# A change to a kernel

A Trainium2 kernel in raw Bass. Each change is traced through the code before it is run; then its result is given, and at the end why.

## The inputs

The reference program's inputs, by name, type and shape:

~~~text
x: float32 [4, 512, 512]
fside_BxS2xS2_0: float32 [4, 512, 512]
ctx_1024: float32 [4, 512, 256]
L0_attn_q_weight: float32 [512, 512]
L0_attn_k_weight: float32 [512, 512]
L0_attn_v_weight: float32 [512, 512]
L0_attn_o_weight: float32 [512, 512]
L0_attn_q_bias: float32 [512]
L0_attn_k_bias: float32 [512]
L0_attn_v_bias: float32 [512]
L0_attn_o_bias: float32 [512]
L0_ffn_router_w: float32 [8, 512]
L0_ffn_w1: float32 [2048, 512]
L0_ffn_b1: float32 [2048]
L0_ffn_w2: float32 [512, 2048]
L0_ffn_b2: float32 [512]
~~~

## The kernel

This version passes the check below. Parts that the changes do not touch are left out, as marked.

~~~python
from contextlib import ExitStack
import concourse.bass as bass
from concourse import mybir
F32, BF16, F16, U32 = mybir.dt.float32, mybir.dt.bfloat16, mybir.dt.float16, mybir.dt.uint32
ALU, ACT, AX = mybir.AluOpType, mybir.ActivationFunctionType, mybir.AxisListType
RMAX = bass.bass_isa.ReduceOp.max
P = 128
B, S, D = 4, 512, 512
T = B * S
NT = T // P
CT = D // P
HEADS, DH = 32, 16
CHUNK = 64
NC = T // CHUNK
GH = 4
NG = HEADS // GH
NI = B * NG
KB = S // P
# ... lines 19 to 32 left out
RING = 4
MROW = 48
Q_PARTS = (0, 0, 1)
K_PARTS = (0, 1, 0)
LOW = 64
ROW_UNIT = 2.0 ** 12
QK_TOP = 2.0 ** 12
QK_BOUND = 1400.0 * QMAX
class Own:
    def __init__(self, eng, sem):
        self.eng, self.sem, self.n = eng, sem, 0
    def __call__(self, ins):
        self.n += 1
        ins.then_inc(self.sem, 1)
        self.eng.wait_ge(self.sem, self.n)
def decoder_kernel(nc, x, fside, ctxw, wq, wk, wv, wo, wt, brows, router, w1, b1, w2, b2, out):
    ctx = ExitStack()
    with ctx:
        def sb(name, shape, dt=F32):
            return ctx.enter_context(nc.sbuf_tensor(name, shape, dt))
        def sem(name):
            return ctx.enter_context(nc.semaphore(name))
        def dram(name, shape, dt=F32):
            return nc.dram_tensor(name, shape, dt, kind="Internal").ap()
        slab = [sb(f"slab{i}", [P, 8192]) for i in range(5)]
        WB = sb("WB", [P, 4, CT, D], BF16)
        X = slab[0][:, :].rearrange("p (t d) -> p t d", d=D)
# ... lines 60 to 66 stand in the diff
        WI = slab[4][:, 4096:6144].bitcast(BF16).rearrange("p (r o d) -> p r o d", r=2, o=CT)
        WTMP = slab[4][:, 6144:8192].rearrange("p (o d) -> p o d", o=CT)
        V = slab[4][:, :].rearrange("p (b g k c) -> p b g k c", b=B, g=NG, k=KB)
        DGI = slab[2][:, 5120:7168].rearrange("p (m d) -> p m d", d=D)
        DGS = slab[2][:, 4096:5120].rearrange("p (m d) -> p m d", d=D)
        SWI = slab[3][:, 6144:7680].rearrange("p (m d) -> p m d", d=D)
        CBP = slab[3][:, 0:768].bitcast(BF16).rearrange("p (m d) -> p m d", d=D)
        DGO, SWIO = slab[4][:, 4352:4864], slab[4][:, 4864:5376]
        CBPO = slab[4][:, 4096:4352].bitcast(BF16)
        QP = slab[2][:, 4096:6144].bitcast(F16).rearrange("p (r h q) -> p r h q", r=RING, h=2)
        KP = slab[2][:, 6144:8192].bitcast(F16).rearrange("p (r h q) -> p r h q", r=RING, h=2)
        PROB = slab[3][:, :].rearrange("p (k h q) -> p k h q", k=KB, h=GH)
        CTX = slab[1][:, :].rearrange("p (g q) -> p g q", q=S)
        H2 = slab[1][:, :].rearrange("p (t d) -> p t d", d=D)
        DIN = (D, FFH)
        def tiles(n, lo, width, dt=F32):
            a = slab[n][:, lo:lo + (width * 4 if dt == F32 else width * 2)]
            a = a if dt == F32 else a.bitcast(dt)
            return a.rearrange("p (t d) -> p t d", t=4)
        def turned(n, lo, w):
            return slab[n][:, lo:lo + w * 2].bitcast(BF16).rearrange("p (i t) -> p i t", i=w // P)
        LSTEPS = 2 * B
        wbf = WB[:, :, :, :].rearrange("p a b c -> p (a b c)").bitcast(F32)
        def chain(n):
            return n % 2
# ... lines 92 to 126 left out
        EARLY = NI - RING
        ROWS_A = (B - 1) * NG * GH
# ... lines 129 to 131 left out
        identf, ones = sb("identf", [P, P]), sb("ones", [P, P])
# ... lines 133 to 135 left out
        VST = HB[:, 2:4].rearrange("p r (k h c) -> p r k h c", k=KB, h=GH)
        stats = sb("stats", [P, NT, 6])
        mv = sb("mv", [P, NT, 2])
        ve, rstd, half = sb("ve", [P, NT]), sb("rstd", [P, NT]), sb("half", [P, NT])
        sw, swi, wamax = sb("sw", [P, 4, CT]), sb("swi", [P, 4, CT]), sb("wamax", [P, CT])
        brow = sb("brow", [4, D])
        hot = sb("hot", [P, S], BF16)
# ... lines 143 to 146 left out
        s0col = sb("s0col", [P, NT])
# ... lines 148 to 150 left out
        NM = SWV[:, 144:144 + 16 * RING].rearrange("p (r n) -> p r n", r=RING)
# ... lines 152 to 200 left out
        LGT = route(S)
# ... lines 202 to 213 left out
        PS = ctx.enter_context(nc.psum_tensor("PS", [P, 8, 512], F32))
        WTRB = PS[:, 4:6, :].rearrange("p a b -> p (a b)").bitcast(BF16).rearrange("p (i o) -> p i o", i=CT)
        QKS = [dram(f"{n}_split", [3, NI, 2 * DH, 2, S], F16) for n in "qk"]
# ... lines 217 to 219 left out
        DEN = dram("denominators", [NI * GH, S])
        BCN = B * CT * (S // CHUNK)
        def bc(ap):
            return ap.unsqueeze(2).broadcast_to([P, ap.shape[1], CHUNK])
# ... lines 224 to 230 left out
        PASSES = ("bias", "scale", "round", "back")
# ... lines 232 to 239 left out
        dve_own, pool_own = sem("dve_own"), sem("pool_own")
# ... lines 241 to 250 left out
        qk_mm, qk_scaled, qk_h, qk_l = (sem(n) for n in ("qk_mm", "qk_scaled", "qk_h", "qk_l"))
        bound_ready, bounds_ready, scale_ready, kp_ready, identh_ready = (
            sem(n) for n in ("bound_ready", "bounds_ready", "scale_ready", "kp_ready", "identh_ready"))
        split_out = [sem(f"split_out{r}") for r in range(3)]
        v_mm, v_scaled = sem("v_mm"), sem("v_scaled")
        qk_in = [sem(f"qk_in{r}") for r in range(RING)]
# ... lines 257 to 267 left out
        l_xabs, l_wabs, l_h2, l_max, l_maxt, l_ratio, l_root, l_roots, l_row, l_xs, l_scale, l_xscaled, l_scaled, l_xq, l_wq, l_qt, l_rowt, l_out = (
            sem("l_" + n) for n in ("xabs", "wabs", "h2", "max", "maxt", "ratio", "root", "roots", "row", "xs", "scale", "xscaled", "scaled", "xq", "wq", "qt",
# ... lines 270 to 283 left out
        def steps(eng, body):
            for i in range(RING):
                body(i, i)
            with eng.Fori(1, NI // RING - 1) as n:
                for r in range(RING):
                    body(n * RING + r, r)
            for i in range(NI - RING, NI):
                body(i, i % RING)
        ORDER = [(0, 0), (1, 0), (0, 1), (1, 1), (2, 0), (2, 1), (3, 0), (3, 1)]
        DONE = {k: ORDER.index((k, 1)) for k in range(KB)}
# ... lines 294 to 307 left out
        def qk_banks(u):
            return 2 * (u % 2)
# ... lines 310 to 313 left out
        def early_pairs(u):
            first = sum(PAIRS_AT[:u])
            return list(enumerate(EARLY_PAIRS))[first:first + PAIRS_AT[u]]
        def exists(j):
            return not isinstance(j, int) or 0 <= j < NI
# ... lines 319 to 323 left out
        def wait(eng, semaphore, value):
            if not isinstance(value, int) or value > 0:
# ... lines 326 to 328 left out
        def _(sp):
            weights = (wq, wk, wv, wo)
            def load_w(m):
                sp.dma_start(WR[:, m % 2], weights[m].rearrange("(o p) d -> p o d", p=P)).then_inc(w_in[m], 16)
            def load_x(b):
                sp.dma_start(X[:, 4 * b:4 * b + 4], x[b].rearrange("(t p) d -> p t d", p=P)).then_inc(x_in[b], 16)
# ... lines 335 to 340 left out
            sp.dma_start(brow[:, :], brows).then_inc(b_in, 16)
            for m in (2, 3):
                sp.wait_ge(wi_ready, m - 1)
                load_w(m)
            for m in range(4):
                sp.dma_start(WT3[:, m] if m < 3 else WOT[:, :, :], wt[m].rearrange("(i p) o -> p i o", p=P)).then_inc(wt_in, 16)
            def load_qk(i, r):
                for a in range(2):
                    for m, dst in enumerate((QP, KP)):
                        src = QKS[m][:, bass.ds(i, 1), DH * a:DH * a + DH].rearrange("s i j h q -> j (s i) (h q)")
                        sp.dma_start(dst[LOW * a:LOW * a + MROW, r].rearrange("p h q -> p (h q)"),
                                     src).then_inc(qk_in[r], 16)
            def store_split(u):
                sp.wait_ge(qk_l, u + 1)
                half, m, o = u // 8, u % 2, u % 8 // 2
                for slot, part in enumerate((Q_PARTS, K_PARTS)[m]):
                    sp.dma_start(QKS[m][slot].rearrange("(b g) x h q -> (g x h) b q", b=B)[P * o:P * o + P, 2 * half:2 * half + 2],
                                 SPLIT[:, u % 3, part].rearrange("p (b q) -> p b q", b=2)).then_inc(split_out[u % 3], 16)
            def send_maxima(j, r):
                wait(sp, mt_copied, j + 1)
                for a in range(2):
                    sp.dma_start(QP[LOW * a + MROW:LOW * a + MROW + 2, r % RING].rearrange("c h (t q) -> c (h t) q", t=4),
                                 MT[16 * a:16 * a + 16, r % 2]).then_inc(mrow_in[r % 2], 16)
            for u in range(NT):
                store_split(u)
# ... lines 366 to 377 stand in the diff
            for r in range(3):
                sp.wait_ge(split_out[r], 48 * len(range(r, NT, 3)))
            def send_context(i, r):
                sp.wait_ge(cx_copied, i + 1)
                g = (i - r % 2) // 2 if isinstance(i, int) else (i - r % 2) * S
                for h in range(GH):
                    p0 = 64 * (r % 2) + DH * h
                    dst = CTX[p0:p0 + DH, g] if isinstance(i, int) else slab[1][p0:p0 + DH, bass.ds((i - r % 2) * (S // 2), S)]
                    sp.dma_start(dst, CXS[32 * h:32 * h + DH, r % 2]).then_inc(cx_out[r % 2], 16)
                sp.dma_start(DEN[bass.ds(i * GH, GH)], CXS[DH:P:32, r % 2]).then_inc(cx_out[r % 2], 16)
            def body(i, r):
                if exists(i + 3):
                    wait(sp, st_ready, 16 * i)
                    load_qk(i + 3, (r + 3) % RING)
                if exists(i + 1):
                    send_maxima(i + 1, r + 1)
                if not (isinstance(i, int) and i == 0):
                    send_context(i - 1, (r - 1) % RING)
                if isinstance(i, int) and i == EARLY:
                    sp.dma_start(DENS[0:ROWS_A], DEN[0:ROWS_A]).then_inc(den_in[0], 16)
            steps(sp, body)
            send_context(NI - 1, RING - 1)
            for c in cx_out:
                sp.wait_ge(c, 5 * 16 * (NI // 2))
            sp.dma_start(DENS[ROWS_A:P], DEN[ROWS_A:P]).then_inc(den_in[1], 16)
            sp.wait_ge(pv_done, KB * NI)
            for n in range(LSTEPS):
                if n >= 4:
                    sp.wait_ge(l_wq, n - 3)
                src = (fside, ctxw)[layer(n)][batch(n)]
                sp.dma_start(LW[chain(n)][layer(n)], src.rearrange("(o p) d -> p o d", p=P)).then_inc(lw_in[n % 4], 16)
            sp.wait_ge(l_wmax, LSTEPS)
            sp.dma_start(RWRAW[0:E], router).then_inc(rw_in, 16)
            sp.dma_start(b1col[:, :], b1.rearrange("(j p) -> p j", p=P), allow_slow_non_contiguous=True).then_inc(b12_in, 16)
            sp.dma_start(b2row, b2.unsqueeze(0).broadcast_to([P, D])).then_inc(b12_in, 16)
            sp.wait_ge(x2_done, 3)
            sp.dma_start(WRAW1, w1.rearrange("(c p) f -> p c f", p=P)).then_inc(w1_in, 16)
            for k, b in enumerate((0, 2, 1, 3)):
                sp.wait_ge(x2_done, k + 1)
                sp.dma_start(out[b].rearrange("(t p) d -> p t d", p=P), X[:, 4 * b:4 * b + 4]).then_inc(x2_out, 16)
            sp.wait_ge(logit_mm, B)
            sp.dma_start(WRAW2, w2.rearrange("(j p) o -> p j o", p=P)).then_inc(w2_in, 16)
            sp.wait_ge(y_out, 16 * ST)
        @block.gpsimd
        def _(pool):
# ... lines 423 to 426 left out
            own(nc.gpsimd.memset(half[:, :], -0.5))
            nc.gpsimd.memset(ones[:, :], 1.0).then_inc(consts, 1)
            own(nc.gpsimd.memset(rnd[:, 0:1], ROUND))
            nc.gpsimd.memset(rnd[:, 1:2], -ROUND).then_inc(consts, 1)
            def diagonal(dst, scale, signal):
                nc.gpsimd.tensor_tensor(dst.rearrange("p (o q) -> p o q", q=P),
                                        identf[:, :].unsqueeze(1).broadcast_to([P, CT, P]),
                                        scale.unsqueeze(2).broadcast_to([P, CT, P]), ALU.mult).then_inc(signal, 1)
# ... lines 435 to 442 left out
            def inv_std(lo, hi, k):
                pool.wait_ge(ve_ready, k)
                r, v, h = (by_chain(a[:, :])[:, :, lo:hi] for a in (rstd, ve, half))
# ... lines 446 to 458 left out
            for u in range(NT):
                pool.wait_ge(qk_h, u + 1)
                nc.gpsimd.tensor_tensor(SPLIT[:, u % 3, 1], XF[u % 3], SPLIT[:, u % 3, 0], ALU.subtract).then_inc(qk_l, 1)
            pool.wait_ge(v_scaled, NT)
            own(nc.gpsimd.memset(VST[:, :, :, :, DH:32], 1.0))
            def body(i, r):
                wait(pool, pv_done, KB * (i - 1))
                src = slab[4][:, bass.ds(i * (KB * 64), KB * 64)].rearrange("p (k h j) -> p k h j", k=KB, h=GH)
                for k in range(KB):
                    ins = nc.gpsimd.tensor_copy(VST[:, r % 2, k, :, 0:DH], src[:, k])
                ins.then_inc(vst_ready, 1)
                if isinstance(i, int) and i in (EARLY, EARLY + 1):
                    n = 64 * (i - EARLY)
                    nc.gpsimd.tensor_copy(SPREAD.rearrange("p (r j) -> p r j", j=DH)[:, n:n + 64],
                                          identf[:, n:n + 64].unsqueeze(2).broadcast_to([P, 64, DH])).then_inc(consts, 1)
# ... lines 474 to 489 left out
            def inv_std_of(b, k):
                pool.wait_ge(ve_ready, k)
                t = slice(KB * b, KB * b + KB)
                nc.gpsimd.tensor_tensor(rstd[:, t], ve[:, t], half[:, t], ALU.pow).then_inc(rstd_ready, 1)
# ... lines 494 to 512 left out
            for h in range(2):
                own(nc.gpsimd.tensor_copy(later[:, h].rearrange("p (t e) -> p t e", e=E),
                                          same.unsqueeze(1).broadcast_to([P, 2 * NT, E])))
# ... lines 516 to 521 left out
            def root_of_norm(k):
                pool.wait_ge(f_sum, k + 1)
                nc.gpsimd.tensor_tensor(froot[:, k:k + 1], froot[:, k:k + 1], half[:, 0:1], ALU.pow).then_inc(f_top, 1)
# ... lines 525 to 538 left out
        def _(dve):
# ... lines 540 to 551 left out
            def moments(lo, hi):
                for t in range(NT):
                    if lo <= t // KB % 2 < hi:
# ... lines 555 to 558 left out
            def moments_of(b):
                for t in range(KB * b, KB * b + KB):
                    ins = nc.vector.bn_aggr(mv[:, t], stats[:, t])
                own(ins)
                nc.vector.tensor_scalar(ve[:, KB * b:KB * b + KB], mv[:, KB * b:KB * b + KB, 1], LN_EPS, None,
# ... lines 564 to 589 left out
            def chunk_bias_parts(k, ps, scale, part, first=0):
                y = CBY[:, first:first + part.shape[1]]
                dve.wait_ge(cb_ready, k)
                own(nc.vector.tensor_tensor(y, ps, scale, ALU.mult))
# ... lines 594 to 599 left out
            def projection_scales():
                for m in range(2):
                    ins = nc.vector.tensor_tensor(AQ[:, m], s0[:, :].unsqueeze(1).broadcast_to([P, CT, NC]),
                                                  sw[:, m].unsqueeze(2).broadcast_to([P, CT, NC]), ALU.mult)
# ... lines 604 to 607 left out
            def scaled(u):
                half, m, o = u // 8, u % 2, u % 8 // 2
                dve.wait_ge(qk_mm, u + 1)
                if u >= 3:
                    dve.wait_ge(qk_l, u - 2)
                ps = PS[:, qk_banks(u):qk_banks(u) + 2].rearrange("p a (n k) -> p (a n) k", k=CHUNK)
                nc.vector.tensor_tensor(by_chunk(XF[u % 3]), ps, bc(AQ[:, m, o, 16 * half:16 * half + 16]),
                                        ALU.mult).then_inc(qk_scaled, 1)
            def quantise(k, bias_parts):
                s = small
                flat = {n: s[n][:, :] for n in s}
                def each_tile(ap):
                    return ap[:, :].rearrange("p (b n) -> p b n", b=B).unsqueeze(2).broadcast_to([P, B, CT, NC // B])
# ... lines 621 to 643 left out
                own(nc.vector.tensor_tensor(flat["mn"].rearrange("p (c b n) -> p c b n", b=B, c=CT), over_channels(s["cbias"]),
                                            s0i[:, :].rearrange("p (b n) -> p b n", b=B).unsqueeze(1).broadcast_to(
                                                [P, CT, B, NC // B]), ALU.mult))
                nc.vector.tensor_copy(CBX[k - 1].rearrange("p c (b g n) -> p (c b) g n", b=B, g=4),
                                      flat["mn"].rearrange("p (c n) -> p c n", n=NC // B).unsqueeze(2).broadcast_to(
                                          [P, CT * B, 4, NC // B]))
                for n, m in enumerate(((0, 1, 2), (3,))[k - 1]):
                    ins = nc.vector.tensor_scalar(PICKS[k - 1][n].rearrange("p (b g n) -> p b g n", b=B, g=4),
                                                  s0i[0:4, :].rearrange("p (b n) -> p b n", b=B).unsqueeze(2).broadcast_to(
                                                      [4, B, 4, NC // B]), identf[0:4, m:m + 1], None, ALU.mult)
                ins.then_inc(cbt_ready, 1)
                own(nc.vector.tensor_scalar(tm[:, :].bitcast(U32), tmaxb[:, :].bitcast(U32), 23, None, ALU.logical_shift_right))
                own(nc.vector.tensor_scalar(top_bits[:, :], tmaxb[:, :].bitcast(U32), MANTISSA, None, ALU.bitwise_and))
                own(nc.vector.tensor_tensor(four(s["inv"]), four(s["pw"]).bitcast(U32), each_tile(tm).bitcast(U32), ALU.subtract))
                own(nc.vector.tensor_tensor(four(s["sc"]), four(s["mx"]).bitcast(U32), each_tile(top_bits), ALU.is_gt))
                own(nc.vector.tensor_tensor(flat["sc"], flat["sc"], flat["inv"], ALU.add))
                own(nc.vector.tensor_scalar(flat["sc"], flat["sc"], -7.0, EXPONENT, ALU.max, ALU.mult))
                own(nc.vector.tensor_scalar(bits("inv"), flat["sc"], 127.0 * EXPONENT, None, ALU.add))
                own(nc.vector.tensor_scalar(tm[:, :], tmaxb[:, :], 1.0 / QMAX, None, ALU.mult))
                own(nc.vector.tensor_tensor(four(s["sc"]), four(s["inv"]), each_tile(tm), ALU.mult))
                own(nc.vector.tensor_scalar(flat["sc"], flat["sc"], 1e-9, None, ALU.max))
                own(nc.vector.reciprocal(flat["inv"], flat["sc"]))
                nc.vector.tensor_tensor(four(s["pws"]), four(s["sc"]), each_tile(s0i), ALU.mult).then_inc(qs_ready, 1)
                dve.wait_ge(qs_ready, k)
                def one_pass(kind, lo, hi):
                    part, v = quantised(lo, hi)
                    if kind == "bias":
                        own(nc.vector.tensor_tensor(v, v, bc(s["cbias"][:, lo:hi]), ALU.subtract))
                    if kind == "scale":
                        own(nc.vector.tensor_tensor(v, v, bc(s["inv"][:, lo:hi]), ALU.mult))
                    if kind == "round":
                        own(nc.vector.tensor_scalar(part, part, ROUND, ROUND, ALU.add, ALU.subtract))
                    if kind == "back":
                        nc.vector.tensor_tensor(by_chunk(QTF[:, CHUNK * lo:CHUNK * hi]), v, bc(s["pws"][:, lo:hi]),
# ... lines 678 to 688 stand in the diff
                    if k == 1:
                        scaled(u)
                    one_pass(kind, Q_HALF, Q_DVE)
            own(nc.vector.tensor_copy(COMB.rearrange("p (t j) -> p t j", j=8), identb[0:8, 0:8].unsqueeze(1).broadcast_to([8, 16, 8])))
            own(nc.vector.tensor_copy(GROUP.rearrange("p (b g j) -> p b g j", b=4, g=4),
                                      identf[0:4, 0:4].unsqueeze(1).unsqueeze(3).broadcast_to([4, 4, 4, 8])))
            dve.wait_ge(hot_mm, 2)
            nc.vector.tensor_copy(hot[:, :], PS[:, 7, :]).then_inc(hot_ready, 1)
            nc.vector.tensor_copy(below[:, :], PS[:, 6, 0:2]).then_inc(hot_ready, 1)
            for b in range(B):
                dve.wait_ge(x_in[b], 16)
                statistics(KB * b, KB * b + KB)
                if b < 2:
                    weight(b)
            bound_of_scores()
            moments(0, 2)
            weight(2)
            dve.wait_ge(rstd_ready, 1)
            normal_rows(1, range(NT))
            weight(3)
            for b in range(B):
                dve.wait_ge(rows_out, KB * (b + 1))
                extremes(b)
            def bias_parts():
                dve.wait_ge(swi_out, 1)
                chunk_bias_parts(1, PS[:, 4:6], SWI[:, 0:2], CBP[:, 0:2])
                chunk_bias_parts(1, PS[:, 7:8], SWI[:, 2:3], CBP[:, 2:3], 2)
            quantise(1, bias_parts)
            nc.vector.tensor_copy(identh, identf[:, :]).then_inc(identh_ready, 1)
            def maxima_of_pair(j, x, ring, bank):
# ... lines 719 to 721 left out
                if x == 7:
# ... lines 723 to 725 left out
                    nc.vector.tensor_scalar(MS_PARTS[:, 0], nm, 1.0 / ROW_UNIT, None, ALU.mult).then_inc(ms_ready, 1)
                    dve.wait_ge(ms_ready, 2 * j + 1)
                    nc.vector.scalar_tensor_tensor(MS_PARTS[:, 1], nm, 1.0 / ROW_UNIT, MS_PARTS[:, 0], ALU.mult,
# ... lines 729 to 733 left out
            for u in range(NT):
                if u >= len(PASSES):
                    scaled(u)
                early = early_pairs(u)
                for _, (j, x) in early[:1]:
# ... lines 739 to 741 left out
                for _, (j, x) in early[1:]:
                    maxima_of_pair(j, x, j, EARLY_BANK)
            def maxima(i, r):
                for j, ahead, x, n in pairs(i):
                    maxima_of_pair(j, x, (r + ahead) % RING, SBANKS[x % 2])
                    if n == TURN_STEP and exists(i + 1):
                        turned_maxima(i + 1, (r + 1) % RING, STBANK[TURN % 3])
                if isinstance(i, int) and i == NI - 2:
                    turned_maxima(i + 1, (r + 1) % RING, STBANK[TURN % 3])
# ... lines 751 to 764 left out
            def bias_parts():
                dve.wait_ge(swi_out, 3)
                chunk_bias_parts(2, PS[:, 7:8], SWIO.unsqueeze(1), CBPO.unsqueeze(1))
            quantise(2, bias_parts)
# ... lines 769 to 771 left out
            for t in range(NT):
# ... lines 773 to 775 left out
                nc.vector.scalar_tensor_tensor(HB[:, t % 4], PS[:, t % 4], s0col[:, t:t + 1], SWO[:, :],
# ... lines 777 to 782 left out
            for b in (0, 2):
                statistics(KB * b, KB * b + KB)
# ... lines 785 to 793 left out
            def weight_maxima(n):
                dve.wait_ge(l_wabs, n + 1)
                largest_of_tiles(LWM[chain(n)][:, 0:width(n)], absolute(ABSW, n), l_wmax)
# ... lines 797 to 818 left out
            def smooth(n):
                c, w = chain(n), width(n)
                for a, v in enumerate((xin(n), LW[c][layer(n)])):
                    dve.wait_ge(l_row, 2 * n + a + 1)
                    nc.vector.tensor_tensor(v, v, PS[:, 4 * c + 2 + a:4 * c + 3 + a, 0:w].broadcast_to([P, 4, w]),
# ... lines 824 to 841 left out
                    dve.wait_ge(l_silu, 2 * (n // 4) + c + 1)
                    own(nc.vector.tensor_tensor(LA[c], LH[c][:, :, 0:FFH], LH[c][:, :, FFH:D], ALU.mult))
                else:
                    b = batch(n)
                    dve.wait_ge(l_h, 4 * n + 4)
                    nc.vector.tensor_tensor(X[:, 4 * b:4 * b + 4], X[:, 4 * b:4 * b + 4], LH[c], ALU.add
                                            ).then_inc(x2_done, 1)
                    dve.wait_ge(x2_done, 2 * (n // 4) + c + 1)
                    if n < 6:
                        statistics(4 * b, 4 * b + 4)
            def prepare(n):
                scaled_maxima(n)
                if n + 1 < LSTEPS:
                    weight_maxima(n + 1)
                ratio(n)
                both_roots(n)
            def meanwhile(n):
                if n == 0:
                    statistics(3 * KB, 4 * KB)
                if n == 1:
                    moments(1, 2)
                if n in (2, 3):
                    second_norm(n + 2)
                if n in (4, 5):
# ... lines 866 to 873 stand in the diff
            for n in range(LSTEPS):
                smooth(n)
                if n:
                    product(n - 1)
                steps_of_rounding(n)
                if n and n - 1 not in (2, 3):
                    finish(n - 1)
                if n + 1 < LSTEPS:
                    prepare(n + 1)
                meanwhile(n)
            dve.wait_ge(rstd_ready, 4)
            normal_rows(2, NORM2[0:4])
            nc.vector.tensor_reduce(same, identf[:, :].rearrange("p (k e) -> p e k", e=E), AX.X, ALU.add).then_inc(same_ready, 1)
            own(nc.vector.memset(RWT, 0.0))
            dve.wait_ge(rwt_ready, 1)
            nc.vector.tensor_copy(RWT[:, :, 0:E], PS[:, 3, 0:CT * E].rearrange("p (c e) -> p c e", e=E)).then_inc(rwt_ready, 1)
            statistics(KB, 2 * KB)
            moments_of(1)
            normal_rows(2, NORM2[4:6], 4)
            product(LSTEPS - 1)
            finish(LSTEPS - 1)
            normal_rows(2, NORM2[6:8], 6)
            statistics(3 * KB, 4 * KB)
            moments_of(3)
# ... lines 898 to 918 left out
            nc.vector.tensor_tensor(LG, LG, mxl.unsqueeze(2).broadcast_to([P, NT, E]), ALU.subtract).then_inc(lg_ready, 1)
# ... lines 920 to 922 left out
            own(nc.vector.tensor_tensor(PR, PR, wgt.unsqueeze(2).broadcast_to([P, NT, E]), ALU.mult))
# ... lines 924 to 934 left out
            own(nc.vector.tensor_tensor(OH, iota8.unsqueeze(1).broadcast_to([P, 2 * NT, E]),
                                        idxf.rearrange("p k t -> p (k t)").unsqueeze(2).broadcast_to([P, 2 * NT, E]),
# ... lines 937 to 957 left out
            own(nc.vector.tensor_tensor(LG, iota8.unsqueeze(1).broadcast_to([P, NT, E]),
                                        tile.unsqueeze(2).broadcast_to([P, NT, E]), ALU.is_equal))
            nc.vector.tensor_tensor(TILE_META, LG.unsqueeze(3).broadcast_to([P, NT, E, RECORD]),
                                    META.unsqueeze(2).broadcast_to([P, NT, E, RECORD]), ALU.mult)
            for n in range(0, NT, 4):
                nc.vector.tensor_tensor(PLACE[:, n:n + 4], iotap.unsqueeze(1).broadcast_to([P, 4, P]),
                                        row[:, n:n + 4].unsqueeze(2).broadcast_to([P, 4, P]), ALU.is_equal
# ... lines 965 to 1025 left out
        def _(pe):
# ... lines 1027 to 1037 left out
            nc.tensor.matmul(PS[:, 7, :].rearrange("p (j c) -> p j c", c=CHUNK),
                             COMB,
                             identb[0:8, 0:8].unsqueeze(2).broadcast_to([8, 8, CHUNK]), start=True,
# ... lines 1041 to 1063 left out
            for m in range(3):
                pe.wait_ge(dgi_ready, m + 1)
                nc.tensor.matmul(PS[:, m, :], ones[:, :], DGI[:, m], start=True, stop=True).then_inc(swi_ready, 1)
            pe.wait_ge(dg_ready, 1)
            nc.tensor.matmul(PS[:, 4, :], ones[:, :], DGS[:, 0], start=True, stop=True).then_inc(swrow_ready, 1)
# ... lines 1069 to 1075 left out
                    ins = nc.tensor.matmul(PS[:, bank, :], PICKS[k - 1][n], brow[:, :], start=False, stop=True)
                ins.then_inc(cb_ready, 1)
            pe.wait_ge(swi_out, 1)
            pe.wait_ge(wt_in, 64)
            pe.wait_ge(b_in, 16)
            pe.wait_ge(swi_out, 2)
            chunk_bias(1, 0, (4, 5, 7))
            pe.wait_ge(hot_ready, 2)
            pe.wait_ge(q_dve, 1)
            def score_pair(j, x, ring, bank):
                if x == 0:
                    pe.wait_ge(qk_in[ring], j * (64 // RING) + (64 - 64 // RING * ring))
                p, t = x // 4, x % 4
                for a in range(2):
                    rows = slice(LOW * a, LOW * a + MROW)
                    ins = nc.tensor.matmul(PS[:, bank + a, :], QP[rows, ring, p, P * t:P * t + P], KP[rows, ring, p, :],
                                           start=True, stop=True)
                ins.then_inc(s_ready, 1)
            def turned_in(j, bank):
                pe.wait_ge(ms_ready, 2 * j + 2)
                nc.tensor.transpose(PS[0:32, bank, 0:64].bitcast(F16), MS, identh).then_inc(mt_ready, 1)
            def early_scores(n, j, x):
                wait(pe, s_free, n)
                score_pair(j, x, j, EARLY_BANK)
            def scores(i, r, lo, hi):
# ... lines 1101 to 1117 stand in the diff
                    pe.wait_ge(cbp_ready, 1)
                for q in range(2):
                    b = 2 * half + q
                    ins = nc.tensor.matmul(PS[:, qk_banks(u) + q, :], CBP[32 * b:32 * b + PARTS, m, P * o:P * o + P],
                                           hot[32 * b:32 * b + PARTS, :], start=False, stop=True)
                ins.then_inc(qk_mm, 1)
            def values(u):
                if u == TURN_AT + 1:
                    pe.wait_ge(mt_copied, 1)
                if u >= 2:
                    pe.wait_ge(v_scaled, u - 1)
                for i in range(CT):
                    nc.tensor.matmul(PS[:, 6 + u % 2, :], QT[:, u // 4, i, P * (u % 4):P * (u % 4) + P], WB[:, 2, i],
                                     start=i == 0, stop=False)
            def values_bias(u):
                r0, c0 = 32 * (u // KB), P * (u % KB)
                if u == 0:
# ... lines 1135 to 1153 stand in the diff
                    pe.wait_ge(v_scaled, u)
# ... lines 1155 to 1162 stand in the diff
            def turn_maxima_of(j, i):
                wait(pe, probs, 16 * i + TURN - 2)
                turned_in(j, STBANK[TURN % 3])
            def st_bank_free(i, t):
                n = st_turn(t) - 3
                if n < 0:
                    wait(pe, probs, 16 * (i - 1) + (14, 15, 13)[n + 3] + 1)
                elif n != TURN:
                    pe.wait_ge(probs, 16 * i + (n if n < TURN else n - 1) + 1)
                elif exists(i + 1):
                    pe.wait_ge(mt_copied, i + 2)
                else:
                    pe.wait_ge(probs, 16 * i + n - 2)
            def context(i, r, k, half):
                if half == 0:
                    pe.wait_ge(probs, 16 * i + 2 * DONE[k] + 2)
                    if k == 0:
                        pe.wait_ge(vst_ready, i + 1)
                        wait(pe, cx_copied, i)
                cols = slice(S // 2 * half, S // 2 * half + S // 2)
                for h in range(GH):
                    ins = nc.tensor.matmul(PS[32 * h:32 * h + 32, 6, cols], VST[:, r % 2, k, h, :], PROB[:, k, h, cols],
                                           start=k == half == 0, stop=k == KB - 1, skip_group_check=True)
                if half:
                    ins.then_inc(pv_done, 1)
            def body(i, r):
                if isinstance(i, int) and i == NI - 1:
                    pe.wait_ge(s_free, 8 * NI)
                for s, (k, p) in enumerate(ORDER):
# ... lines 1192 to 1194 left out
                    for a in range(2):
                        st_bank_free(i, 2 * s + a)
                        rows = slice(LOW * a, LOW * a + MROW + 2)
                        nc.tensor.matmul(PS[:, st_bank(2 * s + a), :], KP[rows, r, p, P * k:P * k + P], QP[rows, r, p, :],
                                         start=True, stop=True).then_inc(st_ready, 1)
                    if s < 4 and not (isinstance(i, int) and i == 0):
                        context(i - 1, (r - 1) % RING, 2 + s // 2, s % 2)
# ... lines 1202 to 1205 left out
                    if isinstance(i, int) and i == NI - 1 and s in SPREADS:
                        n = sum(SPREADS[q] for q in SPREADS if q < s)
                        spread(n, n + SPREADS[s])
            def spread(lo, hi):
                for n in range(lo, hi):
                    early = n < ROWS_A * DH // P
                    if n == 0 or n == ROWS_A * DH // P:
                        pe.wait_ge(consts, 6)
                        pe.wait_ge(rd_ready, 1 if early else 2)
# ... lines 1215 to 1218 left out
                    rows = ROWS_A if early else P
# ... lines 1220 to 1222 left out
            for k in (2, 3):
                for half in range(2):
                    context(NI - 1, RING - 1, k, half)
# ... lines 1226 to 1229 left out
            nc.tensor.matmul(PS[:, 6, :], ones[:, :], DGO, start=True, stop=True).then_inc(swi_ready, 1)
            chunk_bias(2, 3, (7,))
            pe.wait_ge(q_dve, 3)
            for t in range(NT):
# ... lines 1234 to 1238 left out
                for i in range(CT):
                    nc.tensor.matmul(PS[:, t % 4, :], QT[:, t // 4, i, P * (t % 4):P * (t % 4) + P], WB[:, 3, i], start=i == 0,
                                     stop=False)
                r0, c0 = 32 * (t // KB), P * (t % KB)
# ... lines 1243 to 1256 left out
            def in_every_row(bank, column):
                return nc.tensor.matmul(bank, column.broadcast_to([P, P]), identf[:, :], start=True, stop=True)
# ... lines 1259 to 1265 left out
            def turn(n, k):
# ... lines 1267 to 1271 left out
                for i in range(width(n) // P):
                    for t in range(4):
                        ins = nc.tensor.transpose(ps[:, S * i + P * t:S * i + P * t + P],
# ... lines 1275 to 1306 left out
            def logits(n):
                b = (0, 2, 1, 3)[n]
                pe.wait_ge(rows_out, NT + 4 * n + 4)
                for i in range(CT):
                    for q in range(KB):
# ... lines 1312 to 1326 left out
            nc.tensor.matmul(PS[:, 1, 1:2], ones[:, :], fsum[:, 1:2], start=True, stop=True)
            nc.tensor.matmul(PS[:, 1, 0:1], ones[:, :], fsum[:, 0:1], start=True, stop=False)
            nc.tensor.matmul(PS[:, 1, 0:1], ones[:, :], fsumb, start=False, stop=True).then_inc(f_mm, 1)
# ... lines 1330 to 1336 left out
            for h in range(2):
                ins = nc.tensor.matmul(PS[:, 5, 0:2 * NT * E], totals[:, h:h + 1].broadcast_to([P, P]), later[:, h], start=False,
# ... lines 1339 to 1344 left out
            nc.tensor.matmul(PS[:, 7, 0:NT], rank_totals[0:NT, 0:1].broadcast_to([NT, P]), strict[0:NT], start=False,
# ... lines 1346 to 1353 left out
            nc.tensor.matmul(PS[:, 4, 0:1], ones[:, :], fsum[:, 2:3], start=True, stop=True).then_inc(f_mm, 1)
            norm(3, ST // 2)
            pe.wait_ge(x_lo, ST // 2)
            for n in range(2 * FT):
# ... lines 1358 to 1366 left out
                for i in range(CT):
                    for a, b in HALVES:
                        ins = nc.tensor.matmul(PS[:, n % 4], W1T[:, a, i, P * j:P * j + P], XGT[:, b, i, S * h:S * h + S],
# ... lines 1370 to 1383 left out
        def _(act):
            def weight(m):
                act.wait_ge(wb_tr, m + 1)
                nc.scalar.activation(WB[:, m], WTRB, ACT.Copy).then_inc(wb_out, 1)
            def turned_rows(n, dst, bank):
                act.wait_ge(rows_tr, n + 1)
                nc.scalar.activation(dst, PS[:, bank].rearrange("p (c q) -> p c q", c=CT), ACT.Copy).then_inc(rows_out, 1)
# ... lines 1391 to 1393 left out
            def round_weight(m):
# ... lines 1395 to 1397 left out
                for o in range(CT):
                    nc.scalar.activation(WTMP[:, o], WR[:, m % 2, o], ACT.Identity, bias=rnd[:, 0:1],
                                         scale=swi[:, m, o:o + 1]).then_inc(w_scaled, 1)
# ... lines 1401 to 1404 left out
            def quantise(k):
# ... lines 1406 to 1408 left out
                for bias, scale in ((small["ind"], None), (None, small["inv"])):
                    if scale:
                        act.wait_ge(qs_ready, k)
                    for q in range(lo, hi):
                        part, _ = quantised(q, q + 1)
                        nc.scalar.activation(part, part, ACT.Identity, bias=bias[:, q:q + 1] if bias else rnd[:, 0:1],
                                             scale=scale[:, q:q + 1] if scale else 1.0).then_inc(q_step, 1)
                    count_q[0] += hi - lo
                    act.wait_ge(q_step, count_q[0])
                nc.scalar.activation(a, a, ACT.Identity, bias=rnd[:, 1:2]).then_inc(q_step, 1)
                count_q[0] += 1
                act.wait_ge(q_step, count_q[0])
                for q in range(lo, hi):
                    part, _ = quantised(q, q + 1)
                    ins = nc.scalar.activation(QTF[:, CHUNK * q:CHUNK * q + CHUNK], part, ACT.Copy,
                                               scale=small["pws"][:, q:q + 1])
                ins.then_inc(q_act, 1)
            count_q = [0]
            act.wait_ge(consts, 3)
            round_weight(0)
            round_weight(1)
            weight(0)
            weight(1)
            norm(1, range(NT))
            round_weight(2)
            round_weight(3)
            weight(2)
            weight(3)
            act.wait_ge(swi_ready, 3)
            nc.scalar.activation(SWI, PS[:, 0:3], ACT.Copy).then_inc(swi_out, 1)
# ... lines 1439 to 1458 stand in the diff
                nc.scalar.activation(CXS[:, r % 2], PS[:, 6, :], ACT.Copy).then_inc(cx_copied, 1)
# ... lines 1460 to 1465 stand in the diff
                    act.wait_ge(st_ready, 16 * i + t + 1)
                    if p == a == 0:
                        wait(act, pv_done, KB * (i - 1) + k + 1)
                    nc.scalar.activation(PROB[:, k, 2 * a + p], PS[:, st_bank(t), :], ACT.Exp,
                                         scale=score_scale).then_inc(probs, 1)
                    if t == 7 and not (isinstance(i, int) and i == 0):
                        copy_context(i - 1, (r - 1) % RING)
            steps(act, body)
            copy_context(NI - 1, RING - 1)
            act.wait_ge(swi_ready, 4)
            nc.scalar.activation(SWIO, PS[:, 6, :], ACT.Copy).then_inc(swi_out, 1)
            quantise(2)
            def silu(n):
                act.wait_ge(l_h, 4 * n + 4)
                gate = LH[chain(n)][:, :, 0:FFH]
                nc.scalar.activation(gate, gate, ACT.Silu).then_inc(l_silu, 1)
            def magnitude_of_w(n):
                act.wait_ge(lw_in[n % 4], 16 * (n // 4 + 1))
                if n:
                    act.wait_ge(l_wmax, n)
                nc.scalar.activation(absolute(ABSW, n), LW[chain(n)][layer(n)], ACT.Abs).then_inc(l_wabs, 1)
            def magnitude_of_x(n):
                before = 2 * (n // 4) + chain(n)
                act.wait_ge(l_h2, 4 * before + 4)
# ... lines 1490 to 1495 left out
            for n in range(LSTEPS):
# ... lines 1497 to 1504 left out
                for t in range(4):
                    nc.scalar.activation(LW[c][a][:, t], LW[c][a][:, t], ACT.Identity, bias=rnd[:, 0:1],
                                         scale=lin[c][:, 1, t:t + 1]).then_inc(l_scaled, 1)
# ... lines 1508 to 1510 left out
                nc.scalar.activation(ROWW[c], PS[:, 4 * c], ACT.Copy).then_inc(l_out, 1)
                xi = xin(n)
                for t in range(4):
                    nc.scalar.activation(xi[:, t], xi[:, t], ACT.Identity, bias=rnd[:, 0:1],
                                         scale=lin[c][:, 0, t:t + 1]).then_inc(l_xscaled, 1)
                act.wait_ge(l_xscaled, 4 * n + 4)
                nc.scalar.activation(LXQ[c][a], xi, ACT.Identity, bias=rnd[:, 1:2]).then_inc(l_xq, 1)
                for k, dst in ((1, LWT), (0, LXT)):
                    ps = PS[:, 4 * c + 2 * (1 - k):4 * c + 2 * (1 - k) + 2].rearrange("p a b -> p (a b)").bitcast(BF16)
                    act.wait_ge(l_qt, 2 * n + 2 - k)
                    nc.scalar.activation(dst[c][a], ps[:, 0:4 * width(n)].rearrange("p (i t) -> p i t", t=S),
                                         ACT.Copy).then_inc(l_out, 1)
            nc.scalar.activation(spare, rnd[:, 0:1], ACT.Exp, scale=0.0).then_inc(lg_exp, 1)
# ... lines 1524 to 1532 left out
            for k in range(4):
                nc.scalar.activation(W1T[:, 0, :, D * k:D * k + D], WRAW1[:, :, D * k:D * k + D], ACT.Copy,
                                     scale=fw[:, 0:1]).then_inc(wt_out, 1)
# ... lines 1536 to 1544 left out
            for n in range(2 * FT):
# ... lines 1546 to 1552 left out
                nc.scalar.activation(HB[:, n % 4], PS[:, n % 4], ACT.Gelu, bias=b1col[:, j:j + 1],
                                     scale=fback1).then_inc(gelu_done, 1)
                act.wait_ge(gelu_done, n + 1)
                nc.scalar.activation(HID[h][:, 0, j], HB[:, n % 4], ACT.Copy, scale=fhid).then_inc(gelu_out, 1)
                if n in (1, 3, 5, 7):
                    k = n // 2
                    act.wait_ge(f_scales, 3)
                    nc.scalar.activation(W2T[:, 0, 4 * k:4 * k + 4], WRAW2[:, 4 * k:4 * k + 4], ACT.Copy,
                                         scale=fw[:, 1:2]).then_inc(wt_out, 1)
# ... lines 1562 to 1589 left out
~~~

## The check

Each version is built for the chip and then run in the instruction-level simulator with its race detector on. The run must end, and the outputs must be finite and agree with the reference within bounds. A version can fail by a data race, a semaphore race, a deadlock, NaN or inf, wrong values, a read of memory that it has not written, or a refusal by the build. The simulator fills memory that was never written with NaN and refuses most reads of bytes that still belong to an earlier tile.

## Change 1, to the kernel above

~~~diff
--- before.py
+++ after.py
@@ -60,7 +60,7 @@
         HT = slab[1][:, :].rearrange("p (b c t) -> p b c t", b=B, c=CT)
         QT = slab[2][:, 0:4096].bitcast(BF16).rearrange("p (b c t) -> p b c t", b=B, c=CT)
         QTF = slab[2][:, 0:4096].bitcast(BF16)
-        XF = [slab[3][:, 1024 * n:1024 * n + 1024] for n in range(1, 4)]
+        XF = [slab[3][:, 1024 * n:1024 * n + 1024] for n in (3, 1, 2)]
         SPLIT = slab[3][:, 4096:7168].bitcast(F16).rearrange("p (r s t) -> p r s t", r=3, s=2)
         WT3 = slab[3][:, 0:6144].rearrange("p (m i o) -> p m i o", m=3, i=CT)
         WR = slab[4][:, 0:4096].rearrange("p (r o d) -> p r o d", r=2, o=CT)
@@ -366,12 +366,13 @@
                 if u == TURN_AT:
                     send_maxima(0, 0)
                 if u == 2:
-                    sp.wait_ge(kp_ready, 1)
+                    sp.wait_ge(kp_ready, 2)
                     sp.wait_ge(split_out[0], 48)
                     sp.wait_ge(split_out[1], 48)
                     load_qk(0, 0)
                     load_qk(1, 1)
                 if u == 7:
+                    sp.wait_ge(kp_ready, RING)
                     sp.wait_ge(split_out[2], 48)
                     sp.wait_ge(split_out[0], 48 * 2)
                     load_qk(2, 2)
@@ -678,11 +679,11 @@
                                                 ALU.mult).then_inc(q_dve, 1)
                 for kind in PASSES:
                     one_pass(kind, 0, Q_HALF)
-                bias_parts()
                 for u in range(2):
                     ins = nc.vector.tensor_copy(s0col[64 * u:64 * u + 64, :],
                                                 s0[64 * u:64 * u + 64, :].rearrange("p (t u) -> p u t", u=2)[:, u])
                     own(ins)
+                bias_parts()
                 if k == 1:
                     projection_scales()
                 for u, kind in enumerate(PASSES):
@@ -866,8 +867,8 @@
                     finish(n - 2)
                 if n == 5:
                     moments(0, 1)
+            weight_maxima(0)
             second_norm(0)
-            weight_maxima(0)
             prepare(0)
             statistics(KB, 2 * KB)
             second_norm(1)
@@ -1101,17 +1102,16 @@
                 for j, ahead, x, n in pairs(i, lo, hi):
                     wait(pe, s_free, 8 * j + x - 1)
                     score_pair(j, x, (r + ahead) % RING, SBANKS[x % 2])
-            def projected(u):
+            def projected(u, q):
                 half, m, o = u // 8, u % 2, u % 8 // 2
                 if u == 8:
                     pe.wait_ge(q_dve, 2)
                     pe.wait_ge(q_act, 1)
                 if u >= 2:
                     pe.wait_ge(qk_scaled, u - 1)
-                for q in range(2):
-                    for i in range(CT):
-                        nc.tensor.matmul(PS[:, qk_banks(u) + q, :], WB[:, m, i, P * o:P * o + P], QT[:, 2 * half + q, i],
-                                         start=i == 0, stop=False)
+                for i in range(CT):
+                    nc.tensor.matmul(PS[:, qk_banks(u) + q, :], WB[:, m, i, P * o:P * o + P], QT[:, 2 * half + q, i],
+                                     start=i == 0, stop=False)
             def projected_bias(u):
                 half, m, o = u // 8, u % 2, u % 8 // 2
                 if u == 0:
@@ -1135,19 +1135,23 @@
                     pe.wait_ge(cbp_ready, 2)
                 nc.tensor.matmul(PS[:, 6 + u % 2, :], hot[r0:r0 + PARTS, c0:c0 + P], CBP[r0:r0 + PARTS, 2], start=False,
                                  stop=True).then_inc(v_mm, 1)
-            projected(0)
+            for q in range(2):
+                projected(0, q)
             values(0)
-            projected(1)
+            for q in range(2):
+                projected(1, q)
             projected_bias(0)
             projected_bias(1)
             values_bias(0)
             values(1)
             values_bias(1)
             for u in range(2, NT):
-                projected(u)
+                projected(u, 0)
+                for n, (j, x) in early_pairs(u - 1)[1:]:
+                    early_scores(n, j, x)
+                projected(u, 1)
                 projected_bias(u)
-                early = early_pairs(u)
-                for n, (j, x) in early[:1]:
+                for n, (j, x) in early_pairs(u)[:1]:
                     early_scores(n, j, x)
                 if u == TURN_AT:
                     pe.wait_ge(identh_ready, 1)
@@ -1155,8 +1159,6 @@
                     turned_in(0, TURN_BANK)
                 values(u)
                 values_bias(u)
-                for n, (j, x) in early[1:]:
-                    early_scores(n, j, x)
             pe.wait_ge(qk_scaled, NT)
             pe.wait_ge(v_scaled, NT)
             pe.wait_ge(s_free, len(EARLY_PAIRS))
@@ -1439,20 +1441,27 @@
             act.wait_ge(swrow_ready, 1)
             nc.scalar.activation(SWO[:, :], PS[:, 4], ACT.Copy).then_inc(swi_out, 1)
             quantise(1)
-            nc.scalar.activation(KP.rearrange("p r h q -> p (r h q)"), ones[:, 0:1].broadcast_to([P, RING * 2 * S]), ACT.Copy,
-                                 scale=ROW_UNIT).then_inc(kp_ready, 1)
+            def value_copy(u):
+                act.wait_ge(v_mm, u + 1)
+                nc.scalar.activation(V[:, u // KB, :, u % KB], PS[:, 6 + u % 2].rearrange("p (g c) -> p g c", g=NG), ACT.Copy,
+                                     scale=s0col[:, u:u + 1]).then_inc(v_scaled, 1)
+            def unit_rows(r):
+                nc.scalar.activation(KP[:, r].rearrange("p h q -> p (h q)"), ones[:, 0:1].broadcast_to([P, 2 * S]), ACT.Copy,
+                                     scale=ROW_UNIT).then_inc(kp_ready, 1)
+            for u in range(2):
+                value_copy(u)
             for u in range(NT):
                 act.wait_ge(qk_scaled, u + 1)
                 if u >= 3:
                     act.wait_ge(split_out[u % 3], 48 * (u // 3))
                 nc.scalar.activation(SPLIT[:, u % 3, 0], XF[u % 3], ACT.Copy).then_inc(qk_h, 1)
-                act.wait_ge(v_mm, u + 1)
-                nc.scalar.activation(V[:, u // KB, :, u % KB], PS[:, 6 + u % 2].rearrange("p (g c) -> p g c", g=NG), ACT.Copy,
-                                     scale=s0col[:, u:u + 1]).then_inc(v_scaled, 1)
+                if u >= 2:
+                    value_copy(u)
+                if 1 <= u <= RING:
+                    unit_rows(u - 1)
             act.wait_ge(scale_ready, 1)
             score_scale = act.alloc_register("score_scale")
             act.load(score_scale, qk_scale[0:1, 2:3].bitcast(mybir.dt.int32))
-            act.wait_ge(qk_l, NT)
             def copy_context(i, r):
                 act.wait_ge(pv_done, KB * i + KB)
                 wait(act, cx_out[r % 2], 40 * (i - r % 2))
@@ -1460,6 +1469,8 @@
             def body(i, r):
                 for t in range(16):
                     (k, p), a = ORDER[t // 2], t % 2
+                    if isinstance(i, int) and i == 0 and 1 <= t <= 3:
+                        act.wait_ge(qk_l, NT - 3 + t)
                     if isinstance(i, int) and i == 0 and t == 8:
                         for q in range(3):
                             act.wait_ge(split_out[q], 48 * len(range(q, NT, 3)))
~~~

### Trace

1. The hunks in order.
- XF order: XF[0] = slab3 3072:4096, XF[1] = 1024:2048, XF[2] = 2048:3072.
- SP: `kp_ready` thresholds become 2 at u=2 and RING=4 at u=7.
- DVE `quantise`: the s0col copies go ahead of `bias_parts()`, for k=1 and k=2.
- DVE: `weight_maxima(0)` goes ahead of `second_norm(0)`.
- PE: `projected` is split per q; early pairs after the first of step u move between the two halves of step u+1.
- ACT: the KP fill is cut into four `unit_rows`; value copies 0 and 1 are hoisted; `qk_l` waits move to t=1..3 of body 0.

2. XF and the exps. SPLIT starts at 4096, CBP ends at 768, and XF still covers 1024:4096, so the union is unchanged. PROB[k,h] sits at 512*(4k+h).
- t=0, (0,0), a=0: 0:512.
- t=1, h=2: 1024:1536, inside XF[1].
- t=2, k=1, h=0: 2048:2560, inside XF[2].
- t=3, k=1, h=2: 3072:3584, inside XF[0].

The last users are u=13 in XF[1], u=14 in XF[2] and u=15 in XF[0]. `act.wait_ge(qk_l, NT - 3 + t)` gives 14, 15 and 16, so u=13, 14 and 15 respectively are finished in Pool. Later tiles t=4..7 (512, 1536, 2560, 3584) come after all three waits. The rotation fits exactly.

3. Does t=0 now overwrite something Pool or PE still reads? It covers 0:512, which holds CBP. CBP's readers on PE are `projected_bias` and `values_bias`. ACT waits for `st_ready` 1, set by a matmul issued after all of them; the Trainium skill (TensorE page) states that matmuls complete in program order. From t=8 on the SPLIT range is guarded by the `split_out` waits, and by then qk_l is 16. Nothing is left open here.

4. s0col. value_copy(0) and (1) read `s0col[:, u:u + 1]` without a prior `qk_scaled` wait. What orders the DVE write? ACT waits `v_mm` 1; PE's `values_bias(0)` waits `cbp_ready` 2, which the DVE `bias_parts` produces (the increment line is left out). The s0col copies now come before `bias_parts()` and each ends in `own(ins)`, so both halves are complete before cbp_ready. Had the copies stayed after it, this would have raced; the hunk supplies the edge. For k=2, ACT's last value copy is long past: Pool waits `v_scaled` NT before VST, and PE before the score loop. s0col does not depend on the bias.

5. V writes come earlier. V for u=0,1 lies in slab4 0:2048, formerly WR. WR is read by DVE `weight` and by ACT `round_weight`. ACT's reads precede in its own queue and passed through its waits; DVE's precede cbp_ready. CBY and AQ placements are left out. AQ is used until u=15, alongside V copies in the old order too, so it cannot be in V. PS bank 7 for values(1) is also read by the second `chunk_bias_parts`; PE issues values(1) after values_bias(0), hence after cbp_ready 2.

6. Start-up cycle check. PE: projected(0), values(0), projected(1), the biases, values(1), values_bias(1). None of these waits for qk_scaled or v_scaled (both start at u=2). So v_mm reaches 2 and ACT's hoisted copies finish. Then ACT u=0 waits qk_scaled 1, which DVE gives after qk_mm 1. DVE scaled(3) waits qk_l 1, from Pool after qk_h 1. PE projected(2,0) waits qk_scaled 1. Progress holds.

7. unit_rows. KP[:, r] is [P,2,512] F16, 512 words at 6144+512r; the source is ones broadcast to [P,1024], matching 1024 elements. Calls fall at u=1..4 with r=0..3, for four increments. SP at u=2 needs 2, after ACT u=2; load_qk(0,0) and (1,1) touch only r=0,1. SP at u=7 needs 4, after ACT u=4, before load_qk(2,2). Rows 48,49 and 112,113 keep the unit because the DMA writes MROW=48 rows. PE sees the fill through kp_ready, the DMA and `qk_in`. The former DGI bytes (up to 7168) were released to ACT by `act.wait_ge(swi_ready, 3)` and `act.wait_ge(swrow_ready, 1)`.

8. Can SP's u=2 wait deadlock? kp_ready 2 needs value_copy(2), so v_mm 3, so PE's values(2), which follows `early_pairs(2)[:1]`. An early pair at u=2 would wait for qk_in[0], and close a circle. `PAIRS_AT` is left out. A pair at u=2 would also have stalled PE on a DMA chain that only starts after store_split(2), so a schedule beginning there is unlikely; from u=3 on the circle does not exist, since v_mm 3 is then already given. ACT u=3 needs split_out[0] 48, from a store SP already issued. No printed line establishes the hang.

9. Moved early pairs. The order of n: first of u, then the rest of u inside u+1, then first of u+1. It is still monotone, so `wait(pe, s_free, n)` matches DVE's order. DVE after scaled(u) may wait for the rest of u, which PE issues after projected(u+1,0). That needs qk_scaled u, met by scaled(u-1), already done. The second half repeats the same threshold. Middle trip u=9: projected(9,0) needs 8, pairs of 8 follow, projected(9,1), bias, qk_mm 10; DVE reaches scaled(9) after the pairs of 8. No circle.

10. The ends of that loop. u=2 takes `early_pairs(1)[1:]`; the old PE never issued any for u=1, so that entry is empty in a passing schedule. At the other end, `early_pairs(15)[1:]` is no longer issued anywhere. If PAIRS_AT[15] were 2 or more, DVE and `pe.wait_ge(s_free, len(EARLY_PAIRS))` would hang. The value is left out; with 0 or 1 nothing is lost.

11. Accumulation and turning. The group in bank qk_banks(u) stays open across early scores in EARLY_BANK and the next bank. The Trainium skill (PSUM page) says a first matmul clears only its own bank's bits, so the sums survive provided the banks differ. Projections hold 0-3 and values 6-7; EARLY_BANK is left out but was already live beside both, since scores of step u waited for DVE while projections went on. At TURN_AT all eight maxima for j=0 were due by the first pair of that step; the pairs of TURN_AT-1 are still ahead of it.

12. `weight_maxima(0)` first: it waits `l_wabs` 1, from ACT's magnitude_of_w(0), which needs only lw_in for n=0. SP gives that after pv_done. Whether ACT has something before it that needs second_norm(0) lies in lines 1490-1504, partly left out. l_wmax 1 coming sooner meets magnitude_of_w(1)'s wait sooner, on the other chain's LW. Both DVE calls precede `prepare(0)` still.

13. Weighing. The printed edges all close. The riskiest new access is ACT's hoisted read of s0col, closed by the copies with `own(ins)` preceding `bias_parts()` and by cbp_ready 2. The remaining exposure is a hang if PAIRS_AT has a pair at u=2 or more than one at u=15. The fitted waits point to a consistent rework, so a pass is forecast.

Verdict before the run: it passes the check (chance of passing: 79 in 100).

### Result

The version passed the check. It also gave the right result on a Trainium2 chip.

## Why change 1 passed

A near version failed with a data race:

~~~text
RaceCondition: Single-core race (core 0)
READ(s0col) without proper synchronization with prior op WRITE(s0col) which is DVE instruction #126, but this READ is only synchronized with DVE instructions through #125.
Prior Instruction I-1125 : DVE TensorCopy out=[dt.float32@s0col_set:[[16, 64], [1, 16]]] in=[dt.float32@s0_set:[[32, 64], [2, 16]]]  update:S[dve_own]++1
Current Instruction I-6419 : ACT Activation wait:S[v_mm]>=1 out=[dt.float32@slab4_set:[[8192, 128], [256, 8], [1, 64]]] in=[dt.float32@PS_set+3072:[[4096, 128], [1, 512]], 0, dt.float32@s0col_set:[[16, 128], [1, 1]], 0] func=ActivationFunctionType.Copy  update:S[v_scaled]++1
~~~

From that version to this one:

~~~diff
--- before.py
+++ after.py
@@ -680,9 +680,9 @@
                 for kind in PASSES:
                     one_pass(kind, 0, Q_HALF)
-                bias_parts()
                 for u in range(2):
                     ins = nc.vector.tensor_copy(s0col[64 * u:64 * u + 64, :],
                                                 s0[64 * u:64 * u + 64, :].rearrange("p (t u) -> p u t", u=2)[:, u])
                     own(ins)
+                bias_parts()
                 if k == 1:
                     projection_scales()
~~~

ACT now runs `value_copy(0)` and `value_copy(1)` before its first `act.wait_ge(qk_scaled, u + 1)`. In the kernel before the change that wait came first, and DVE issued `scaled(0)` only after both s0col copies had passed `own(ins)`, so it covered the read of `s0col[:, u:u + 1]`. The hoisted read has only `v_mm`. PE raises it in `values_bias(0)`, after `pe.wait_ge(cbp_ready, 2)`, and DVE's `bias_parts()` leads to that value (the increment is left out).

The copies therefore must be complete before `bias_parts()` leads to that value, and the moved line puts them there, each closed by `own(ins)`.

In the near version `bias_parts()` stood first. Its message names ACT I-6419, waiting only `v_mm` >= 1 and reading PS+3072, which is bank 6 and u=0. It is ordered with DVE through #125, while the s0col copy I-1125 is #126. #125 is likely the end of the work in `bias_parts()`. The rule, from the message, is that a semaphore orders a reader only with the producer's instructions completed before the signal; a later write on the same queue is not covered.

Another exposed place, the first exps over XF, is held by waits for `qk_l` 14, 15 and 16 at t=1, 2 and 3.

The trace in hindsight. The forecast was right. Step 4 decided it: it named the lost `qk_scaled` wait, the chain through `v_mm` and `cbp_ready` 2, and the race that the old place of the copies would give, which the near version's message confirms. Steps 8, 10, 11 and 12 rested on left-out lines (`PAIRS_AT`, `EARLY_BANK`, ACT's linear loop), and step 5 on unprinted placements of CBY and AQ. The pass settles that no early pair closes the circle at u=2, and that step 15 has at most one pair, since a second would never be issued by PE and `s_free` would fall short.

To carry over. When a consumer's work is hoisted above a wait, list every operand that the wait covered, scale columns included, and check that each one's write completes before the producer's signal that still remains in the chain.
